# A change to a kernel

A Trainium2 kernel in raw Bass. Each change is traced through the code before it is run; then its result is given, and at the end why.

## The inputs

From the reference program:

~~~python
kernel_name = 'mk_seq_postln_d1_jaxref_r8_1ed4a5'
~~~

The reference program's inputs, by name, type and shape:

~~~text
L0_attn_u: float32 [32, 256, 128]
L0_attn_a_params: float32 [64]
L0_attn_B_w: float32 [128, 128]
L0_attn_C_w: float32 [128, 128]
L0_attn_D: float32 [128]
L0_ffn_router_w: float32 [128, 8]
L0_ffn_router_b: float32 [8]
L0_ffn_sw1: float32 [128, 256]
L0_ffn_sb1: float32 [256]
L0_ffn_sw2: float32 [256, 128]
L0_ffn_sb2: float32 [128]
L0_ffn_rw1: float32 [8, 128, 256]
L0_ffn_rb1: float32 [8, 256]
L0_ffn_rw2: float32 [8, 256, 128]
L0_ffn_rb2: float32 [8, 128]
~~~

## The kernel

This version passes the check below. Parts that the changes do not touch are left out, as marked.

~~~python
from contextlib import ExitStack
import numpy as np
import concourse.bass as bass
from concourse import mybir
F32 = mybir.dt.float32
F32R = mybir.dt.float32r
BF16 = mybir.dt.bfloat16
I32 = mybir.dt.int32
U32 = mybir.dt.uint32
ALU = mybir.AluOpType
ACT = mybir.ActivationFunctionType
AX = mybir.AxisListType.X
P = 128
SEQ = 256
NSEQ = 32
GT = 512
NG = NSEQ * SEQ // GT
TPG = GT // P
SPG = GT // SEQ
E = 8
K = 2
BLK = 256
NBLK = NG * GT * K // BLK + E
CAP = NG * GT + BLK
NULLS = NBLK - NG * GT * K // BLK
ROW = P + 2
NU = NG * GT // BLK
DEPTH = 4
EARLY = NU // 2
HB = 2
HID = HB * P
B2 = 2 * HID + HB * P
B1 = B2 + P
WROW = B1 + HB
PT = 2 * TPG
QG = 4
QT = QG * TPG
SMALL, BIG = 8, 8 + E + 1
W_DONE = 5
TAB = 10 + 8 * 5
MOMENTS, RSQRT, ROUTE, SLOT = 3, 11, 15, 2
EPS = 1e-5
PEEL = 8
LAST = 14
def shape_constants():
# ... lines 46 to 63 left out
    key = np.tile(E - np.arange(E), (P, 1))
    row01 = np.zeros((P, 2))
    row01[0, 0] = row01[1, 1] = 1
    before = np.triu(np.ones((P, P)), 1)
    start = np.tile(np.arange(E) * CAP, (P, 1))
    blocks = np.tile(np.arange(NBLK), (P, 1))
# ... lines 70 to 79 left out
    pads = np.zeros(((E + NULLS) * BLK, ROW), np.float32)
    pads[:, P + 1] = NG * GT * K + np.arange(len(pads))
    return consts, pads, where
def build(nc, consts, pads, u, a_params, B_w, C_w, D, router_w, router_b, sw1, sb1, sw2, sb2, rw1, rb1, rw2, rb2, out):
    where = shape_constants()[2]
    NCONST = where["meta"][0]
    x_d = u.rearrange("b s d -> (b s) d").rearrange("(g t p) d -> g p t d", p=P, t=TPG)
    out_d = out.rearrange("b s d -> (b s) d").rearrange("(g t p) d -> g p t d", p=P, t=TPG)
    xs_d = nc.dram_tensor("slot_rows", (E * CAP + NULLS * BLK, ROW), F32).ap()
    ys_d = nc.dram_tensor("results", (NG * GT * K + (E + NULLS) * BLK, P), F32).ap()
    y_d = ys_d[0:NG * GT * K, :].rearrange("(g t p k) d -> g p t (k d)", p=P, t=TPG, k=K)
    with ExitStack() as ctx:
        def sb(name, shape, dt=F32):
            return ctx.enter_context(nc.sbuf_tensor(name, shape, dt))
        def sem(name):
            return ctx.enter_context(nc.semaphore(name))
        def sems(name, n=2):
            return [sem(f"{name}{i}") for i in range(n)]
        bank = [ctx.enter_context(nc.psum_tensor(f"bank{i}", [P, 512], F32)) for i in range(8)]
        ps_xT, ps_b1, ps_b2, ps_x1T, ps_lg, ps_rank = bank[0], bank[1], bank[2], bank[3], bank[4], bank[7]
# ... lines 100 to 102 left out
        def const(name):
            return cst[:, where[name][0]:where[name][1]]
# ... lines 105 to 124 left out
        before = sb("before", [P, P], BF16)
        allones = sb("allones", [P, P], BF16)
        wall = sb("wall", [P, E + 1, WROW])
        wshared = sb("wshared", [P, WROW], F32R)
        onesf = sb("onesf", [2, P])
        ones2 = sb("ones2", [2, P], F32R)
        xg = [sb(f"xg{i}", [P, TPG, P]) for i in range(2)]
        uT = [sb(f"uT{i}", [P, GT]) for i in range(2)]
        scan = sb("scan", [P, 3 * GT])
        z1, z2, run = (scan[:, i * GT:(i + 1) * GT] for i in range(3))
        hh = [sb(f"hh{i}", [P, HB, GT]) for i in range(2)]
        hc = [hh[i][:, 0, :] for i in range(2)]
        hs = [hh[i][:, 1, :] for i in range(2)]
        x1b = [sb(f"x1b{i}", [P, TPG, P]) for i in range(2)]
        xr_hi = [sb(f"xr_hi{i}", [P, GT], F32R) for i in range(2)]
        xr_lo = [sb(f"xr_lo{i}", [P, GT], F32R) for i in range(2)]
        st = sb("st", [P, TPG, 6])
        mt = sb("mt", [P, 3, TPG])
# ... lines 143 to 155 left out
        chosen = sb("chosen", [P, PT + 1, E], BF16)
        rank = sb("rank", [P, PT, E])
        hrank = sb("hrank", [P, K, PT, E])
        carry = sb("carry", [P, E])
        meta = sb("meta", [P, NG * TPG, K, 2])
        slots = sb("slots", [P, NG * TPG, K])
        pay = [sb(f"pay{i}", [P, TPG, K, ROW]) for i in range(2)]
        sidx = [sb(f"sidx{i}", [P, TPG, K], U32) for i in range(2)]
        X1 = sb("X1", [P, NG * TPG, P])
        b2f = X1[0:2, NG * TPG - 10:NG * TPG - 1, :]
        b2h = X1[0:2, NG * TPG - 20:NG * TPG - 11, :]
        b1r = X1[0:(E + 1) * HB, NG * TPG - 1, :]
        x1_hi = sb("x1_hi", [P, NG * GT], F32R)
        x1_lo = sb("x1_lo", [P, NG * GT], F32R)
        bt = sb("bt", [1, 6, E])
        bti = sb("bti", [1, E], I32)
        bcmp = scan[0:1, 0:2 * NBLK * E].rearrange("p (k n e) -> p k n e", k=2, e=E)
        bsum = sb("bsum", [1, 4, NBLK])
        btab = sb("btab", [1, 2, NBLK], I32)
        pad_at = sb("pad_at", [1, E], I32)
        xs = [scan[:, i * 2 * ROW:(i + 1) * 2 * ROW].rearrange("p (j c) -> p j c", j=2) for i in range(DEPTH)]
        wb = [sb(f"wb{i}", [P, WROW], F32R)[:, :] for i in range(DEPTH)]
        xt_hi = [xr_hi[i][:, 0:BLK] for i in range(2)]
        xt_lo = [xr_lo[i][:, 0:BLK] for i in range(2)]
        hid = [hh[i][:, 0, :].rearrange("p (b n) -> p b n", b=HB) for i in range(2)]
        hid_s = hh[0][:, 1, :].rearrange("p (b n) -> p b n", b=HB)
        yo = [xg[i // 2][:, i % 2 * 2:i % 2 * 2 + 2, :] for i in range(DEPTH)]
        yidx = [sb(f"yidx{i}", [P, 2], U32) for i in range(DEPTH)]
        wrow = pay[0][:, :, :, :].rearrange("p t k c -> p (t k c)")[:, 0:NBLK * 4].rearrange("p (n j c) -> p n j c", j=2, c=2)
        yb = [pay[i][:, :, :, :].rearrange("p t k c -> p (t k c)")[:, 0:TPG * K * P] for i in range(2)]
        spare = wall[:, :, :].rearrange("p e c -> p (e c)")
        total = [spare[:, i * GT:(i + 1) * GT].rearrange("p (t d) -> p t d", d=P) for i in range(2 * QG)]
        ysum = [x1b[i][:, :, :] for i in range(2)]
        st2 = cosT[:, 0:QT * 6].rearrange("p (t c) -> p t c", c=6)
        mt2 = sinT[:, 0:3 * QT].rearrange("p (c t) -> p c t", c=3)
        rsq2 = sinT[:, 3 * QT:6 * QT].rearrange("p (c t) -> p c t", c=3)
        mean2, veps2 = sinT[:, 6 * QT:7 * QT], sinT[:, 7 * QT:8 * QT]
        rstd2 = [sb(f"rstd2_{i}", [P, QT]) for i in range(2)]
        nbias2 = [sb(f"nbias2_{i}", [P, QT]) for i in range(2)]
        small_in, w_in, null_in = sem("small_in"), sem("w_in"), sem("null_in")
        x_in, x1_kept, hi_kept, lo_kept = sems("x_in"), sems("x1_kept"), sems("hi_kept"), sems("lo_kept")
        scattered = sems("scattered")
        set_pe, set_act, set_dve, w_parts, b2_step, tab = (
            sem(n) for n in ("set_pe", "set_act", "set_dve", "w_parts", "b2_step", "tab"))
        xT_ps, uT_sb, b_ps, z_sb, run_sb, rot_sb, r_ps = (
            sem(n) for n in ("xT_ps", "uT_sb", "b_ps", "z_sb", "run_sb", "rot_sb", "r_ps"))
        stats, moment, rsqrt, rstd_sb, x1_sb, x1T_ps, hi_sb, lo_sb = (
            sem(n) for n in ("stats", "moment", "rsqrt", "rstd_sb", "x1_sb", "x1T_ps", "hi_sb", "lo_sb"))
        lg_ps, lg_sb, lmax, lgs_sb, ex_sb, route, rank_ps, rank_sb, slot_step, slot_sb, pay_sb = (
            sem(n) for n in ("lg_ps", "lg_sb", "lmax", "lgs_sb", "ex_sb", "route", "rank_ps", "rank_sb",
                             "slot_step", "slot_sb", "pay_sb"))
        table, pads_in, shared_in = sem("table"), sem("pads_in"), sem("shared_in")
        xs_in, wb_in = sems("xs_in", DEPTH), sems("wb_in", DEPTH)
        xsT_ps, xt_hi_sb, xt_lo_sb, h_ps, h_sb, y_ps, y_sb, wrow_sb = (
            sem(n) for n in ("xsT_ps", "xt_hi_sb", "xt_lo_sb", "h_ps", "h_sb", "y_ps", "y_sb", "wrow_sb"))
        y_out = sems("y_out", DEPTH)
        sh_ps, sh_sb, sy_ps, sum_sb = (sem(n) for n in ("sh_ps", "sh_sb", "sy_ps", "sum_sb"))
        yb_in = sems("yb_in")
        ysum_sb, total_sb, stats2, moment2, rsqrt2, norm2, out_sb, out_done = (
            sem(n) for n in ("ysum_sb", "total_sb", "stats2", "moment2", "rsqrt2", "norm2", "out_sb", "out_done"))
        keep_go, fetch_go, scatter_go, put_go = (sem(n) for n in ("keep_go", "fetch_go", "scatter_go", "put_go"))
        block = ctx.enter_context(nc.Block())
        def pipeline(eng, step):
            for i in range(-1, PEEL):
                step(i, i % 2)
            with eng.Fori(PEEL, LAST - 1, 2) as i:
                step(i, 0)
                step(i + 1, 1)
            for i in range(LAST, NG + 6):
                step(i, i % 2)
        def is_first(g, n=1):
            return isinstance(g, int) and g < n
        def group(i, lag):
            g = i - lag
            return g if not isinstance(g, int) or 0 <= g < NG else None
        def reused(eng, s, g, depth, each=1):
            if not is_first(g, depth):
                eng.wait_ge(s, (g - (depth - 1)) * each)
        def slot_count(g, v, depth=2):
            return (g - v) * (16 // depth) + 16
        def free_slot(eng, s, g, v, each=1, depth=2):
            if not is_first(g, depth):
                eng.wait_ge(s, slot_count(g - depth, v, depth) * each)
        def tile(a, n):
            return a[:, bass.ds(n, 1), :].rearrange("p o d -> p (o d)")
        def w1_part(w, low, b):
            return w[:, low * HID + b * P:low * HID + (b + 1) * P]
        def w2_block(w, b):
            return w[:, 2 * HID + b * P:2 * HID + (b + 1) * P].bitcast(F32)
        def bias2(w):
            return w[0:2, B2:B2 + P]
        def bias1(w, b):
            return w[:, B1 + b:B1 + b + 1].bitcast(F32)
        def blocks(eng, step):
            for n in range(DEPTH):
                step(n, n, EARLY)
            with eng.Fori(1, NU - EARLY) as k:
                for q in range(DEPTH):
                    step(k * DEPTH + q, q, k + EARLY)
            for n in range(DEPTH * (NU - EARLY), NBLK):
                step(n, n % DEPTH, None)
        @block.sync
        def _(sp):
# ... lines 259 to 266 left out
            for g in range(2):
                sp.dma_start(xg[g][:, :, :], x_d[g]).then_inc(x_in[g], 16)
            big = [(wall[:, 0:E, HID:2 * HID], rw1.rearrange("e d h -> d e h")), (wall[:, E, HID:2 * HID], sw1),
                   (b1r[0:E * HB, :], rb1.rearrange("e (b h) -> (e b) h", b=HB)),
                   (b1r[E * HB:, :], sb1.rearrange("(b h) -> b h", b=HB)),
                   (b2f[0:1, 0:E, :], rb2.unsqueeze(0)), (b2f[1:2, 0:E, :], rb2.unsqueeze(0)),
                   (b2f[0:1, E, :], sb2.unsqueeze(0)), (b2f[1:2, E, :], sb2.unsqueeze(0))]
            for e in range(E + 1):
                src = sw2 if e == E else rw2[e]
                big.append((wall[:, e, 2 * HID:2 * HID + HB * P].rearrange("p (b d) -> p b d", b=HB),
                            src.rearrange("(b h) d -> h b d", b=HB)))
            assert len(big) == BIG
# ... lines 279 to 281 left out
            def step(i, v):
                g = group(i, -2)
                if g is not None and not is_first(g, 2):
                    sp.wait_ge(xT_ps, g - 1)
                    sp.dma_start(xg[v][:, :, :], x_d[bass.ds(g, 1)].rearrange("o p t d -> (o p) t d")).then_inc(x_in[v], 16)
                g = group(i, 2)
                if g is not None:
                    sp.wait_ge(x1_sb, g + 1)
                    if isinstance(g, int) and g == PEEL - 3:
                        sp.wait_ge(w_parts, W_DONE)
                        sp.wait_ge(set_pe, 4)
                    sp.dma_start(X1[:, bass.ds(g * TPG, TPG), :], x1b[v][:, :, :]).then_inc(x1_kept[v], 16)
                g = group(i, 3)
                if g is not None:
                    w = 1 - v
                    sp.wait_ge(hi_sb, g + 1)
                    sp.dma_start(x1_hi[:, bass.ds(g * GT, GT)].bitcast(F32), xr_hi[w][:, :].bitcast(F32)).then_inc(hi_kept[w], 16)
                    sp.wait_ge(lo_sb, g + 1)
                    sp.sem_inc(keep_go, 1)
                    sp.dma_start(x1_lo[:, bass.ds(g * GT, GT)].bitcast(F32), xr_lo[w][:, :].bitcast(F32)).then_inc(lo_kept[w], 16)
            pipeline(sp, step)
            sp.wait_ge(w_parts, W_DONE)
            sp.dma_start(wshared[:, :].bitcast(F32), wall[:, E, :]).then_inc(shared_in, 16)
            sp.wait_ge(table, 1)
            for e in range(E):
                at = sp.value_load(pad_at[0:1, e:e + 1], min_val=e * CAP, max_val=(e + 1) * CAP - BLK)
                sp.dma_start(xs_d[bass.ds(at, BLK), :], pads[e * BLK:(e + 1) * BLK, :]).then_inc(pads_in, 16)
            for v in range(2):
                sp.wait_ge(scattered[v], TPG * K * NG * 8)
            sp.wait_ge(pads_in, E * 16)
            sp.wait_ge(null_in, 16)
            sp.wait_ge(table, 2)
            def fetch(n, q, s):
                row = sp.value_load(btab[0:1, 0, bass.ds(n, 1)], min_val=0, max_val=E * CAP + (NULLS - 1) * BLK)
                e = sp.value_load(btab[0:1, 1, bass.ds(n, 1)], min_val=0, max_val=E - 1)
                reused(sp, xsT_ps, n, DEPTH)
                reused(sp, wrow_sb, n, DEPTH)
                sp.sem_inc(fetch_go, 1)
                sp.dma_start(xs[q], xs_d[bass.ds(row, BLK), :].rearrange("(j p) c -> p j c", p=P)).then_inc(xs_in[q], 16)
                reused(sp, h_sb, n, DEPTH)
                reused(sp, y_ps, n, DEPTH)
                sp.sem_inc(fetch_go, 1)
                sp.dma_start(wb[q].bitcast(F32), wall[:, bass.ds(e, 1), :].rearrange("p o c -> p (o c)")).then_inc(wb_in[q], 16)
            blocks(sp, fetch)
            for q in range(DEPTH):
                sp.wait_ge(y_out[q], 2 * NBLK * 16 // DEPTH)
            def fetch_y(g, v):
                reused(sp, ysum_sb, g, 2)
                sp.dma_start(yb[v].rearrange("p (t c) -> p t c", t=TPG), y_d[bass.ds(g, 1)].rearrange("o p t c -> (o p) t c")).then_inc(yb_in[v], 16)
            def store(g):
                sp.wait_ge(out_sb, g + 1)
                sp.dma_start(out_d[g], total[g % (2 * QG)]).then_inc(out_done, 16)
            for g in range(NG):
                fetch_y(g, g % 2)
                if g >= QG:
                    store(g - QG)
            for g in range(NG - QG, NG):
                store(g)
            sp.wait_ge(out_done, NG * 16)
        @block.tensor
        def _(pe):
            mm = pe.matmul
            pe.wait_ge(small_in, SMALL * 16)
            mm(ps_b1[:, 0:1], const("omega")[0:63, :], apar[0:63, :], start=True, stop=True).then_inc(set_pe, 1)
            mm(ps_b2[:, 0:P], bw[:, :], const("to_basis"), start=True, stop=True)
            mm(ps_b2[:, P:2 * P], bw[:, :], const("to_turned"), start=True, stop=True)
            pe.transpose(ps_b2[:, 2 * P:3 * P], cw[:, :], ident).then_inc(set_pe, 1)
            pe.wait_ge(set_act, 1)
            mm(ps_x1T[:, 0:P], const("from_basis"), cwT[:, :], start=True, stop=True)
            mm(ps_x1T[:, P:2 * P], const("from_turned"), cwT[:, :], start=True, stop=True).then_inc(set_pe, 1)
            pe.wait_ge(w_in, BIG * 16)
            pe.transpose(ps_lg[:, 0:(E + 1) * HB], b1r[:, :], ident[0:(E + 1) * HB, 0:(E + 1) * HB]).then_inc(set_pe, 1)
            def step(i, v):
                w = 1 - v
                g = group(i, 0)
                if g is not None:
                    pe.wait_ge(uT_sb, g + 1)
                    if is_first(g):
                        pe.wait_ge(set_act, 2)
                        pe.wait_ge(tab, 2)
                    reused(pe, z_sb, g, 1)
                    mm(ps_b1[:, :], g1T[:, :], uT[v][:, :], start=True, stop=True)
                    mm(ps_b2[:, :], g2T[:, :], uT[v][:, :], start=True, stop=True).then_inc(b_ps, 1)
                g = group(i, 1)
                if g is not None:
                    pe.wait_ge(rot_sb, g + 1)
                    if is_first(g):
# ... lines 369 to 371 left out
                    for t in range(TPG):
                        c = slice(t * P, (t + 1) * P)
                        mm(ps_r[w][:, c], hc[w][:, c], m1T[:, :], start=True, stop=False)
                        mm(ps_r[w][:, c], hs[w][:, c], m2T[:, :], start=False, stop=False)
# ... lines 376 to 378 left out
                if g is not None:
# ... lines 380 to 386 left out
                    for t in range(TPG):
                        c = slice(t * P, (t + 1) * P)
                        o = ps_lg[:, (w * TPG + t) * E:(w * TPG + t + 1) * E]
                        mm(o, xr_hi[w][:, c], rw_hi[:, :], start=True, stop=False)
# ... lines 391 to 394 left out
                if g is not None:
# ... lines 396 to 400 left out
                    for t in range(TPG):
                        last = pe.transpose(ps_x1T[:, t * P:(t + 1) * P], x1b[v][:, t, :], ident)
                    last.then_inc(x1T_ps, 1)
                g = group(i, -1)
                if g is not None:
                    pe.wait_ge(x_in[w], slot_count(g, w))
                    reused(pe, uT_sb, g, 1)
                    for t in range(TPG):
# ... lines 409 to 426 left out
            def split3(o, w, b, xh, xl):
                mm(o, w1_part(w, 0, b), xh, start=True, stop=False)
                mm(o, w1_part(w, 1, b), xh, start=False, stop=False)
                return mm(o, w1_part(w, 0, b), xl, start=False, stop=True)
            def second(ps, h, w):
                for j in range(BLK // P):
                    o = ps[:, j * P:(j + 1) * P]
                    mm(o, ones2[:, :], bias2(w), start=True, stop=False)
                    for b in range(HB):
                        last = mm(o, h[:, b, j * P:(j + 1) * P], w2_block(w, b), start=False, stop=b == HB - 1)
                return last
            def turn(n, q):
                pe.wait_ge(xs_in[q], slot_count(n, q, DEPTH))
                reused(pe, xt_hi_sb, n, 2)
                reused(pe, xt_lo_sb, n, 2)
                for j in range(2):
                    last = pe.transpose(ps_t[q % 2][:, j * P:(j + 1) * P], xs[q][:, j, 0:P], ident)
                last.then_inc(xsT_ps, 1)
            def first_layer(n, q):
                v = q % 2
                pe.wait_ge(wb_in[q], slot_count(n, q, DEPTH))
                pe.wait_ge(xt_hi_sb, n + 1)
                pe.wait_ge(xt_lo_sb, n + 1)
                reused(pe, h_sb, n, 2)
                for b in range(HB):
                    last = split3(ps_h[v][:, b * BLK:(b + 1) * BLK], wb[q], b, xt_hi[v], xt_lo[v])
                last.then_inc(h_ps, 1)
            def second_layer(n, q):
                pe.wait_ge(h_sb, n + 1)
                reused(pe, y_sb, n, 2)
                second(ps_y[q % 2], hid[q % 2], wb[q]).then_inc(y_ps, 1)
            def shared_first(s):
                reused(pe, sh_sb, s, 1)
                c = bass.ds(s * BLK, BLK)
                for b in range(HB):
                    last = split3(ps_sh[:, b * BLK:(b + 1) * BLK], wshared[:, :], b, x1_hi[:, c], x1_lo[:, c])
                last.then_inc(sh_ps, 1)
            def shared_second(s):
                pe.wait_ge(sh_sb, s + 1)
                reused(pe, sum_sb, s, 1)
                second(ps_sy, hid_s, wshared[:, :]).then_inc(sy_ps, 1)
            def step(n, q, s):
                if not isinstance(n, int) or n + 1 < NBLK:
                    turn(n + 1, (q + 1) % DEPTH)
                first_layer(n, q)
                if not is_first(n):
                    second_layer(n - 1, (q - 1) % DEPTH)
                if s is not None and q == 0:
                    shared_first(s)
                if s is not None and q == 2:
                    shared_second(s)
            shared_first(0)
            with pe.Fori(1, EARLY) as s:
                shared_first(s)
                shared_second(s - 1)
# ... lines 482 to 486 left out
        def _(pool):
            pool.wait_ge(small_in, SMALL * 16)
            pool.tensor_copy(rw_hi[:, :], rw[:, :]).then_inc(w_parts, 1)
            pool.wait_ge(w_parts, 1)
            pool.tensor_tensor(rw_lo[:, :], rw[:, :], rw_hi[:, :].bitcast(F32), ALU.subtract).then_inc(w_parts, 1)
            pool.memset(onesf[:, :], 1.0).then_inc(w_parts, 1)
            pool.memset(wall[:, :, B2:B2 + P], 0.0).then_inc(w_parts, 1)
            pool.wait_ge(w_in, BIG * 16)
            pool.wait_ge(w_parts, 4)
            pool.tensor_copy(ones2[:, :], onesf[:, :])
            pool.tensor_copy(wall[:, :, 0:HID].bitcast(F32R), wall[:, :, HID:2 * HID])
            pool.tensor_copy(b2h[:, :, :].bitcast(F32R), b2f[:, :, :]).then_inc(b2_step, 1)
            pool.wait_ge(b2_step, 1)
            lo = wall[:, :, HID:2 * HID]
            pool.tensor_tensor(lo.bitcast(F32R), lo, wall[:, :, 0:HID], ALU.subtract)
            pool.tensor_tensor(b2f[:, :, :], b2f[:, :, :], b2h[:, :, :], ALU.subtract).then_inc(b2_step, 1)
            pool.wait_ge(b2_step, 2)
            pool.tensor_scalar(b2f[:, :, :], b2f[:, :, :], row1[0:2, :], None, ALU.mult)
            pool.tensor_scalar(b2h[:, :, :], b2h[:, :, :], row0[0:2, :], None, ALU.mult).then_inc(b2_step, 1)
            pool.wait_ge(b2_step, 3)
            pool.wait_ge(w_parts, 4)
            pool.tensor_tensor(wall[0:2, :, B2:B2 + P].bitcast(F32R), b2h[:, :, :], b2f[:, :, :], ALU.add).then_inc(w_parts, 1)
            def scatter(g, v):
                pool.wait_ge(pay_sb, g + 1)
                pool.sem_inc(scatter_go, 1)
                for t in range(TPG):
                    for k in range(K):
                        pool.indirect_dma_start(xs_d, bass.IndirectOffsetOnAxis(ap=sidx[v][:, t, k:k + 1], axis=0),
                                                pay[v][:, t, k, :], None).then_inc(scattered[v], 16)
            with pool.Fori(0, NG - 1, 2) as g:
                scatter(g, 0)
                scatter(g + 1, 1)
            def put(n, q):
                pool.wait_ge(y_sb, n + 1)
                pool.sem_inc(put_go, 1)
                for j in range(2):
                    pool.indirect_dma_start(ys_d, bass.IndirectOffsetOnAxis(ap=yidx[q][:, j:j + 1], axis=0),
                                            yo[q][:, j, :], None).then_inc(y_out[q], 16)
            with pool.Fori(0, NBLK // DEPTH) as k:
                for q in range(DEPTH):
                    put(k * DEPTH + q, q)
            def choices(g, v):
                pool.wait_ge(yb_in[v], slot_count(g, v))
                reused(pool, total_sb, g, 2)
                y = yb[v].rearrange("p (t k d) -> p t k d", k=K, d=P)
                pool.tensor_tensor(ysum[v], y[:, :, 0, :], y[:, :, 1, :], ALU.add).then_inc(ysum_sb, 1)
            choices(0, 0)
            choices(1, 1)
            with pool.Fori(2, NG - 1, 2) as g:
                choices(g, 0)
                choices(g + 1, 1)
        @block.scalar
        def _(act):
            act.wait_ge(set_pe, 2)
            act.copy(cwT[:, :], ps_b2[:, 2 * P:3 * P]).then_inc(set_act, 1)
            act.copy(g1T[:, :], ps_b2[:, 0:P])
            act.copy(g2T[:, :], ps_b2[:, P:2 * P]).then_inc(set_act, 1)
            act.wait_ge(set_pe, 3)
            act.copy(m1T[:, :], ps_x1T[:, 0:P])
            act.copy(m2T[:, :], ps_x1T[:, P:2 * P]).then_inc(set_act, 1)
            act.wait_ge(set_pe, 4)
            act.copy(wall[:, :, B1:B1 + HB], ps_lg[:, 0:(E + 1) * HB].rearrange("p (e b) -> p e b", b=HB)).then_inc(set_act, 1)
            def step(i, v):
                w = 1 - v
                g = group(i, 2)
                if g is not None:
                    act.wait_ge(x1T_ps, g + 1)
                    reused(act, lg_ps, g, 2)
                    free_slot(act, hi_kept[v], g, v)
                    act.copy(xr_hi[v][:, :], ps_x1T[:, :]).then_inc(hi_sb, 1)
                g = group(i, -1)
                if g is not None:
                    act.wait_ge(xT_ps, g + 1)
                    reused(act, r_ps, g, 2)
                    act.copy(uT[w][:, :], ps_xT[:, :]).then_inc(uT_sb, 1)
                g = group(i, 6)
                if g is not None:
                    act.wait_ge(slot_sb, g + (2 - v))
                    act.wait_ge(x1_kept[v], slot_count(g, v))
                    free_slot(act, scattered[v], g, v, TPG * K)
                    c = bass.ds(g * TPG, TPG)
                    act.copy(pay[v][:, :, :, 0:P], X1[:, c, :].unsqueeze(2).to_broadcast([P, TPG, K, P]))
                    act.copy(pay[v][:, :, :, P:ROW], meta[:, c, :, :])
                    act.copy(sidx[v][:, :, :], slots[:, c, :]).then_inc(pay_sb, 1)
                g = group(i, 4) if v == 0 else None
# ... lines 572 to 577 left out
                if g is not None:
# ... lines 579 to 581 left out
                    for t in range(TPG):
                        last = act.activation(x1b[w][:, t, :], ps_r[w][:, t * P:(t + 1) * P], ACT.Identity,
                                              bias=nbias[w][:, t:t + 1], scale=rstd[w][:, t:t + 1])
                    last.then_inc(x1_sb, 1)
            pipeline(act, step)
# ... lines 587 to 589 left out
                act.wait_ge(hi_kept[v], NG * 8)
            def step(n, q, s):
                if not isinstance(n, int) or n + 1 < NBLK:
                    high(n + 1, (q + 1) % 2)
                hidden(n, q)
                if s is not None and q == 0:
                    shared_hidden(s)
            def shared_hidden(s):
                act.wait_ge(sh_ps, s + 1)
                reused(act, sy_ps, s, 1)
                for b in range(HB):
                    last = act.activation(hid_s[:, b, :], ps_sh[:, b * BLK:(b + 1) * BLK], ACT.Gelu, bias=bias1(wshared[:, :], b))
                last.then_inc(sh_sb, 1)
            def high(n, v):
                act.wait_ge(xsT_ps, n + 1)
                reused(act, h_ps, n, 2)
                act.copy(xt_hi[v], ps_t[v][:, 0:BLK]).then_inc(xt_hi_sb, 1)
            def hidden(n, q):
                v = q % 2
                act.wait_ge(h_ps, n + 1)
                reused(act, y_ps, n, 2)
                for b in range(HB):
                    last = act.activation(hid[v][:, b, :], ps_h[v][:, b * BLK:(b + 1) * BLK], ACT.Gelu, bias=bias1(wb[q], b))
                last.then_inc(h_sb, 1)
            shared_hidden(0)
            with act.Fori(1, EARLY) as s:
                shared_hidden(s)
            high(0, 0)
            blocks(act, step)
            for q in range(NG // QG):
                v = q % 2
                act.wait_ge(norm2, q + 1)
                for r in range(QG):
                    for t in range(TPG):
                        x = total[v * QG + r][:, t, :]
                        c = slice(r * TPG + t, r * TPG + t + 1)
                        last = act.activation(x, x, ACT.Identity, bias=nbias2[v][:, c], scale=rstd2[v][:, c])
                    last.then_inc(out_sb, 1)
        @block.vector
        def _(dve):
            T = dve.tensor_tensor
            def linker(s, inc=1):
                n = [0]
                def link(base, ins):
                    n[0] += inc
                    ins.then_inc(s, inc)
                    dve.wait_ge(s, base + n[0])
                return link, n
            link, links = linker(tab)
            dve.wait_ge(small_in, SMALL * 16)
            link(0, dve.tensor_scalar(lam[:, 7:8], dcol[:, :], 1.0, None, ALU.add))
            dve.tensor_scalar(skip[:, :], ident, lam[:, 7:8], None, ALU.mult)
            dve.tensor_copy(before[:, :], const("before"))
            dve.memset(allones[:, :], 1.0)
            dve.memset(chosen[:, PT, :], 0.0)
            dve.tensor_copy(carry[:, :], const("start")).then_inc(set_dve, 1)
            dve.wait_ge(set_pe, 1)
            link(0, dve.tensor_copy(lam[:, 2:3], ps_b1[:, 0:1]))
            link(0, T(lam[:, 3:4], lam[:, 2:3], lam[:, 2:3], ALU.mult))
            link(0, dve.tensor_scalar(lam[:, 4:5], lam[:, 3:4], 1.0, None, ALU.add))
            link(0, dve.reciprocal(lam[:, 5:6], lam[:, 4:5]))
            link(0, dve.tensor_scalar(lam[:, 6:7], lam[:, 3:4], -1.0, 1.0, ALU.mult, ALU.add))
            link(0, T(lam[:, 0:1], lam[:, 6:7], lam[:, 5:6], ALU.mult))
            link(0, dve.tensor_scalar(lam[:, 6:7], lam[:, 2:3], -2.0, None, ALU.mult))
            link(0, T(lam[:, 1:2], lam[:, 6:7], lam[:, 5:6], ALU.mult))
            dve.memset(cosT[:, 0:1], 1.0)
            link(0, dve.memset(sinT[:, 0:1], 0.0))
            n = 1
            while n < SEQ:
# ... lines 659 to 663 left out
                link(0, dve.scalar_tensor_tensor(out=sinT[:, n:2 * n], in0=sinT[:, 0:n], scalar=c,
                                                 in1=tmpT[:, 1, 0:n], op0=ALU.mult, op1=ALU.add))
                T(lam[:, 2:3], s, s, ALU.mult)
                link(0, T(lam[:, 3:4], c, s, ALU.mult))
# ... lines 668 to 675 left out
            def seqs(a):
                return a.rearrange("p (s t) -> p s t", s=SPG)
            def moments(s, g, st, m, mean, veps):
                link, n = linker(s)
                base = g * MOMENTS
                me, mo, qe, qo = st[:, :, 1], st[:, :, 4], st[:, :, 2], st[:, :, 5]
                T(m[:, 0, :], me, mo, ALU.add)
                T(m[:, 1, :], me, mo, ALU.subtract)
                link(base, T(m[:, 2, :], qe, qo, ALU.add))
                dve.tensor_scalar(mean[:, :], m[:, 0, :], 0.5, None, ALU.mult)
                dve.tensor_scalar(m[:, 2, :], m[:, 2, :], 1.0 / P, EPS, ALU.mult, ALU.add)
                link(base, dve.scalar_tensor_tensor(out=m[:, 1, :], in0=m[:, 1, :], scalar=0.25, in1=m[:, 1, :],
                                                    op0=ALU.mult, op1=ALU.mult))
                link(base, T(veps[:, :], m[:, 1, :], m[:, 2, :], ALU.add))
                assert n[0] == MOMENTS
            def reciprocal_root(s, g, x, t, y):
                link, n = linker(s)
                base = g * RSQRT
                link(base, dve.tensor_scalar(t[:, 0, :].bitcast(I32), x.bitcast(I32), 1, None, ALU.logical_shift_right))
                link(base, dve.tensor_scalar(t[:, 1, :].bitcast(I32), t[:, 0, :].bitcast(I32), -1.0, float(0x5F3759DF), ALU.mult, ALU.add))
                for k in range(3):
                    link(base, T(t[:, 0, :], t[:, 1, :], t[:, 1, :], ALU.mult))
                    link(base, dve.scalar_tensor_tensor(out=t[:, 2, :], in0=t[:, 0, :], scalar=-0.5, in1=x, op0=ALU.mult, op1=ALU.mult))
                    o = y if k == 2 else t[:, 1, :]
                    link(base, dve.scalar_tensor_tensor(out=o, in0=t[:, 2, :], scalar=1.5, in1=t[:, 1, :], op0=ALU.add, op1=ALU.mult))
                assert n[0] == RSQRT
            def step(i, v):
                w = 1 - v
                g = group(i, 0)
                if g is not None:
# ... lines 706 to 709 left out
                    for q in range(SPG):
                        c = slice(q * SEQ, (q + 1) * SEQ)
                        last = dve.tensor_tensor_scan(run[:, c], z1[:, c], z2[:, c], 0.0, op0=ALU.add, op1=ALU.add)
                    last.then_inc(run_sb, 1)
                    dve.wait_ge(run_sb, g + 1)
# ... lines 715 to 725 left out
                if g is not None:
                    dve.wait_ge(lg_ps, g + 2)
                    T(lg[:, :, :], ps_lg[:, 0:PT * E].rearrange("p (t e) -> p t e", e=E),
                      rbias[:, :].unsqueeze(1).to_broadcast(per_e), ALU.add).then_inc(lg_sb, 2)
                    dve.wait_ge(lg_sb, g + 2)
                    dve.reduce_max(rc[:, 0, :], lg[:, :, :], AX).then_inc(lmax, 2)
# ... lines 732 to 735 left out
                if g is not None:
                    dve.wait_ge(r_ps, g + 1)
                    for t in range(TPG):
                        last = dve.bn_stats(st[:, t, :], ps_r[w][:, t * P:(t + 1) * P])
                    last.then_inc(stats, 1)
                    dve.wait_ge(stats, g + 1)
# ... lines 742 to 747 left out
                if g is not None:
# ... lines 749 to 751 left out
                    def over_e(a):
                        return a.unsqueeze(2).to_broadcast(per_e)
# ... lines 754 to 757 left out
                    def largest(p, top, best, mask):
                        link(base, dve.reduce_max(top, p, AX))
                        link(base, T(eq[:, 0, :, :], p, over_e(top), ALU.is_equal))
                        link(base, T(eq[:, 1, :, :], eq[:, 0, :, :], keys, ALU.mult))
                        link(base, dve.reduce_max(best, eq[:, 1, :, :], AX))
                        link(base, T(mask, eq[:, 1, :, :], over_e(best), ALU.is_equal))
                    largest(pr[:, :, :], rc[:, 3, :], rc[:, 5, :], hot[:, 0, :, :])
                    link(base, dve.scalar_tensor_tensor(out=pr2[:, :, :], in0=hot[:, 0, :, :], scalar=-2.0, in1=pr[:, :, :],
                                                        op0=ALU.mult, op1=ALU.add))
                    largest(pr2[:, :, :], rc[:, 4, :], rc[:, 6, :], hot[:, 1, :, :])
                    if not is_first(g, 2):
                        dve.wait_ge(rank_ps, g)
                    dve.tensor_copy(meta[:, bass.ds(g * TPG, PT), :, 0].rearrange("p t k -> p k t"), rc[:, 3:5, :])
                    link(base, T(chosen[:, 0:PT, :], hot[:, 0, :, :], hot[:, 1, :, :], ALU.add))
                    assert n[0] == 2 * ROUTE
                g = group(i, 5) if v else None
                if g is not None:
# ... lines 775 to 777 left out
                    ps = ps_rank[:, 0:(PT + 1) * E].rearrange("p (t e) -> p t e", e=E)
                    link(base, T(rank[:, :, :], ps[:, 0:PT, :], carry[:, :].unsqueeze(1).to_broadcast(per_e), ALU.add))
                    T(carry[:, :], ps[:, PT, :], carry[:, :], ALU.add).then_inc(rank_sb, 2)
                    link(base, T(hrank[:, :, :, :], hot[:, :, :, :], rank[:, :, :].unsqueeze(1).to_broadcast([P, K, PT, E]), ALU.mult))
                    assert n[0] == 2 * SLOT
                    dve.reduce_sum(slots[:, bass.ds(g * TPG, PT), :].rearrange("p t k -> p k t"), hrank[:, :, :, :], AX).then_inc(slot_sb, 2)
            pipeline(dve, step)
            link, n = linker(tab)
# ... lines 786 to 789 left out
            link(base, T(cnt, carry[0:1, :], const("start")[0:1, :], ALU.subtract))
            link(base, dve.tensor_scalar(bti[:, :], cnt, float(BLK - 1), None, ALU.add))
            link(base, dve.tensor_scalar(bti[:, :], bti[:, :], 8, None, ALU.logical_shift_right))
            link(base, dve.tensor_copy(nb, bti[:, :]))
            link(base, dve.memset(c, 0.0))
            link(base, dve.tensor_tensor_scan(upto, nb, c, 0.0, op0=ALU.add, op1=ALU.add))
            be = [1, NBLK, E]
            link(base, T(bcmp[:, 0, :, :], const("blocks")[0:1, :].unsqueeze(2).to_broadcast(be),
# ... lines 798 to 802 left out
            link(base, dve.scalar_tensor_tensor(out=btab[:, 0, :], in0=bsum[:, 2, :], scalar=float(BLK), in1=bsum[:, 3, :],
                                                op0=ALU.mult, op1=ALU.add))
            dve.tensor_scalar(btab[:, 1, :], bsum[:, 0, :], float(E - 1), None, ALU.min).then_inc(table, 1)
            for v in range(2):
# ... lines 807 to 811 left out
            def step(n, q, s):
                if not isinstance(n, int) or n + 1 < NBLK:
                    low(n + 1, (q + 1) % DEPTH)
                if not is_first(n):
                    weigh(n - 1, (q - 1) % DEPTH)
                if s is not None and q == 3:
                    add_shared(s)
            def add_shared(s):
                dve.wait_ge(sy_ps, s + 1)
                x = X1[:, bass.ds(s * (BLK // P), BLK // P), :].rearrange("p t d -> p (t d)")
                T(x, ps_sy[:, 0:BLK], x, ALU.add).then_inc(sum_sb, 1)
            def block_rows(n):
                return wrow[:, bass.ds(n, 1), :, :].rearrange("p o j c -> p (o j) c")
            def low(n, q):
                v = q % 2
                dve.wait_ge(xt_hi_sb, n + 1)
                reused(dve, h_ps, n, 2)
                T(xt_lo[v], ps_t[v][:, 0:BLK], xt_hi[v].bitcast(F32), ALU.subtract).then_inc(xt_lo_sb, 1)
                dve.wait_ge(xs_in[q], slot_count(n, q, DEPTH))
                dve.tensor_copy(block_rows(n), xs[q][:, :, P:ROW]).then_inc(wrow_sb, 1)
            def weigh(n, q):
                dve.wait_ge(wrow_sb, n + 1)
                free_slot(dve, y_out[q], n, q, 2, DEPTH)
                dve.tensor_copy(yidx[q][:, :], block_rows(n)[:, :, 1])
                dve.wait_ge(y_ps, n + 1)
                T(yo[q], ps_y[q % 2][:, 0:BLK].rearrange("p (j d) -> p j d", d=P),
                  block_rows(n)[:, :, 0:1].to_broadcast([P, 2, P]), ALU.mult).then_inc(y_sb, 1)
            with dve.Fori(0, EARLY) as s:
                add_shared(s)
            low(0, 0)
            blocks(dve, step)
            weigh(NBLK - 1, (NBLK - 1) % DEPTH)
            dve.wait_ge(sum_sb, NU)
            def quarter(q, v):
                for r in range(QG):
                    g = q * QG + r
                    dve.wait_ge(ysum_sb, g + 1)
                    reused(dve, out_done, g, 2 * QG, 16)
                    T(total[v * QG + r], ysum[r % 2], X1[:, bass.ds(g * TPG, TPG), :], ALU.add).then_inc(total_sb, 1)
                    dve.wait_ge(total_sb, g + 1)
                    for t in range(TPG):
                        last = dve.bn_stats(st2[:, r * TPG + t, :], total[v * QG + r][:, t, :])
                last.then_inc(stats2, 1)
                dve.wait_ge(stats2, q + 1)
                moments(moment2, q, st2, mt2, mean2, veps2)
                reused(dve, out_sb, q, 2, QG)
                reciprocal_root(rsqrt2, q, veps2[:, :], rsq2, rstd2[v][:, :])
                dve.scalar_tensor_tensor(out=nbias2[v][:, :], in0=mean2[:, :], scalar=-1.0, in1=rstd2[v][:, :],
                                         op0=ALU.mult, op1=ALU.mult).then_inc(norm2, 1)
            for q in range(NG // QG):
                quarter(q, q % 2)
_INS = ['L0_attn_u', 'L0_attn_a_params', 'L0_attn_B_w', 'L0_attn_C_w', 'L0_attn_D', 'L0_ffn_router_w', 'L0_ffn_router_b',
        'L0_ffn_sw1', 'L0_ffn_sb1', 'L0_ffn_sw2', 'L0_ffn_sb2', 'L0_ffn_rw1', 'L0_ffn_rb1', 'L0_ffn_rw2', 'L0_ffn_rb2']
_OUTS = [((NSEQ, SEQ, P), 'float32')]
def kernel(**inputs):
    import numpy as _np
    import concourse.bacc as _bacc
    from concourse import mybir as _mybir
    from concourse.bass_utils import run_bass_kernel_spmd as _run
    nc = _bacc.Bacc("TRN2", target_bir_lowering=False, num_devices=1)
    arrays, args = {}, []
    consts, pads, _ = shape_constants()
    for name, a in [("consts", consts), ("pads", pads)] + [(n, inputs[n]) for n in _INS]:
        a = _np.ascontiguousarray(a)
        arrays[f"in_{name}_dram"] = a
        args.append(nc.dram_tensor(f"in_{name}_dram", a.shape, _mybir.dt.from_np(a.dtype), kind="ExternalInput").ap())
    for i, (shape, dtype) in enumerate(_OUTS):
        dt = _mybir.dt.from_np(_np.dtype(dtype))
        args.append(nc.dram_tensor(f"out_{i}_dram", shape, dt, kind="ExternalOutput").ap())
    build(nc, *args)
    r = _run(nc, [arrays], core_ids=[0])
    got = tuple(r.results[0][f"out_{i}_dram"] for i in range(len(_OUTS)))
    return got[0]
~~~

## The check

Each version is built for the chip and then run in the instruction-level simulator with its race detector on. The run must end, and the outputs must be finite and agree with the reference within bounds. A version can fail by a data race, a semaphore race, a deadlock, NaN or inf, wrong values, a read of memory that it has not written, or a refusal by the build. The simulator fills memory that was never written with NaN and refuses most reads of bytes that still belong to an earlier tile.

## Change 1, to the kernel above

~~~diff
--- before.py
+++ after.py
@@ -182,10 +182,9 @@
         yo = [xg[i // 2][:, i % 2 * 2:i % 2 * 2 + 2, :] for i in range(DEPTH)]
         yidx = [sb(f"yidx{i}", [P, 2], U32) for i in range(DEPTH)]
         wrow = pay[0][:, :, :, :].rearrange("p t k c -> p (t k c)")[:, 0:NBLK * 4].rearrange("p (n j c) -> p n j c", j=2, c=2)
-        yb = [pay[i][:, :, :, :].rearrange("p t k c -> p (t k c)")[:, 0:TPG * K * P] for i in range(2)]
-        spare = wall[:, :, :].rearrange("p e c -> p (e c)")
-        total = [spare[:, i * GT:(i + 1) * GT].rearrange("p (t d) -> p t d", d=P) for i in range(2 * QG)]
-        ysum = [x1b[i][:, :, :] for i in range(2)]
+        yb = [(x1_hi, x1_lo)[g // (NG // 2)][:, bass.ts(g % (NG // 2), TPG * K * P)].bitcast(F32)
+              .rearrange("p (t k d) -> p t k d", k=K, d=P) for g in range(NG)]
+        total = [X1[:, g * TPG:(g + 1) * TPG, :] for g in range(NG)]
         st2 = cosT[:, 0:QT * 6].rearrange("p (t c) -> p t c", c=6)
         mt2 = sinT[:, 0:3 * QT].rearrange("p (c t) -> p c t", c=3)
         rsq2 = sinT[:, 3 * QT:6 * QT].rearrange("p (c t) -> p c t", c=3)
@@ -210,7 +209,7 @@
             sem(n) for n in ("xsT_ps", "xt_hi_sb", "xt_lo_sb", "h_ps", "h_sb", "y_ps", "y_sb", "wrow_sb"))
         y_out = sems("y_out", DEPTH)
         sh_ps, sh_sb, sy_ps, sum_sb = (sem(n) for n in ("sh_ps", "sh_sb", "sy_ps", "sum_sb"))
-        yb_in = sems("yb_in")
+        yb_in = sem("yb_in")
         ysum_sb, total_sb, stats2, moment2, rsqrt2, norm2, out_sb, out_done = (
             sem(n) for n in ("ysum_sb", "total_sb", "stats2", "moment2", "rsqrt2", "norm2", "out_sb", "out_done"))
         keep_go, fetch_go, scatter_go, put_go = (sem(n) for n in ("keep_go", "fetch_go", "scatter_go", "put_go"))
@@ -325,18 +324,8 @@
             blocks(sp, fetch)
             for q in range(DEPTH):
                 sp.wait_ge(y_out[q], 2 * NBLK * 16 // DEPTH)
-            def fetch_y(g, v):
-                reused(sp, ysum_sb, g, 2)
-                sp.dma_start(yb[v].rearrange("p (t c) -> p t c", t=TPG), y_d[bass.ds(g, 1)].rearrange("o p t c -> (o p) t c")).then_inc(yb_in[v], 16)
-            def store(g):
-                sp.wait_ge(out_sb, g + 1)
-                sp.dma_start(out_d[g], total[g % (2 * QG)]).then_inc(out_done, 16)
             for g in range(NG):
-                fetch_y(g, g % 2)
-                if g >= QG:
-                    store(g - QG)
-            for g in range(NG - QG, NG):
-                store(g)
+                sp.dma_start(yb[g].rearrange("p t k d -> p t (k d)"), y_d[g]).then_inc(yb_in, 16)
             sp.wait_ge(out_done, NG * 16)
         @block.tensor
         def _(pe):
@@ -525,16 +514,10 @@
             with pool.Fori(0, NBLK // DEPTH) as k:
                 for q in range(DEPTH):
                     put(k * DEPTH + q, q)
-            def choices(g, v):
-                pool.wait_ge(yb_in[v], slot_count(g, v))
-                reused(pool, total_sb, g, 2)
-                y = yb[v].rearrange("p (t k d) -> p t k d", k=K, d=P)
-                pool.tensor_tensor(ysum[v], y[:, :, 0, :], y[:, :, 1, :], ALU.add).then_inc(ysum_sb, 1)
-            choices(0, 0)
-            choices(1, 1)
-            with pool.Fori(2, NG - 1, 2) as g:
-                choices(g, 0)
-                choices(g + 1, 1)
+            pool.wait_ge(sum_sb, NU)
+            for g in range(NG):
+                pool.wait_ge(yb_in, (g + 1) * 16)
+                pool.tensor_tensor(total[g], total[g], yb[g][:, :, 0, :], ALU.add).then_inc(ysum_sb, 1)
         @block.scalar
         def _(act):
             act.wait_ge(set_pe, 2)
@@ -616,15 +599,15 @@
                 shared_hidden(s)
             high(0, 0)
             blocks(act, step)
-            for q in range(NG // QG):
-                v = q % 2
-                act.wait_ge(norm2, q + 1)
-                for r in range(QG):
-                    for t in range(TPG):
-                        x = total[v * QG + r][:, t, :]
-                        c = slice(r * TPG + t, r * TPG + t + 1)
-                        last = act.activation(x, x, ACT.Identity, bias=nbias2[v][:, c], scale=rstd2[v][:, c])
-                    last.then_inc(out_sb, 1)
+            for g in range(NG):
+                act.wait_ge(norm2, g // QG + 1)
+                for t in range(TPG):
+                    c = slice(g % QG * TPG + t, g % QG * TPG + t + 1)
+                    x, v = total[g][:, t, :], g // QG % 2
+                    last = act.activation(x, x, ACT.Identity, bias=nbias2[v][:, c], scale=rstd2[v][:, c])
+                last.then_inc(out_sb, 1)
+                act.wait_ge(out_sb, g + 1)
+                act.dma_start(out_d[g], total[g]).then_inc(out_done, 16)
         @block.vector
         def _(dve):
             T = dve.tensor_tensor
@@ -842,15 +825,15 @@
             blocks(dve, step)
             weigh(NBLK - 1, (NBLK - 1) % DEPTH)
             dve.wait_ge(sum_sb, NU)
-            def quarter(q, v):
+            for q in range(NG // QG):
+                v = q % 2
                 for r in range(QG):
                     g = q * QG + r
                     dve.wait_ge(ysum_sb, g + 1)
-                    reused(dve, out_done, g, 2 * QG, 16)
-                    T(total[v * QG + r], ysum[r % 2], X1[:, bass.ds(g * TPG, TPG), :], ALU.add).then_inc(total_sb, 1)
+                    T(total[g], total[g], yb[g][:, :, 1, :], ALU.add).then_inc(total_sb, 1)
                     dve.wait_ge(total_sb, g + 1)
                     for t in range(TPG):
-                        last = dve.bn_stats(st2[:, r * TPG + t, :], total[v * QG + r][:, t, :])
+                        last = dve.bn_stats(st2[:, r * TPG + t, :], total[g][:, t, :])
                 last.then_inc(stats2, 1)
                 dve.wait_ge(stats2, q + 1)
                 moments(moment2, q, st2, mt2, mean2, veps2)
@@ -858,8 +841,6 @@
                 reciprocal_root(rsqrt2, q, veps2[:, :], rsq2, rstd2[v][:, :])
                 dve.scalar_tensor_tensor(out=nbias2[v][:, :], in0=mean2[:, :], scalar=-1.0, in1=rstd2[v][:, :],
                                          op0=ALU.mult, op1=ALU.mult).then_inc(norm2, 1)
-            for q in range(NG // QG):
-                quarter(q, q % 2)
 _INS = ['L0_attn_u', 'L0_attn_a_params', 'L0_attn_B_w', 'L0_attn_C_w', 'L0_attn_D', 'L0_ffn_router_w', 'L0_ffn_router_b',
         'L0_ffn_sw1', 'L0_ffn_sb1', 'L0_ffn_sw2', 'L0_ffn_sb2', 'L0_ffn_rw1', 'L0_ffn_rb1', 'L0_ffn_rw2', 'L0_ffn_rb2']
 _OUTS = [((NSEQ, SEQ, P), 'float32')]
~~~

### Trace

1. The diff, hunk by hunk.
- Views: `yb` becomes 16 views, 0 to 7 in `x1_hi` and 8 to 15 in `x1_lo`; `total` becomes 16 slices of `X1`; `spare` and `ysum` go.
- `yb_in`: two semaphores become one.
- Sync: `fetch_y`, `store` and their waits go; 16 loads `y_d[g]` to `yb[g]` are issued in a row, each adding 16 to `yb_in`.
- GpSimd: one wait on `sum_sb`, then 16 in-place adds of choice 0 into `total[g]`, each adding 1 to `ysum_sb`.
- Scalar: the normalisation runs per g, waits for its own `out_sb`, then issues the store, adding 16 to `out_done`.
- Vector: choice 1 is added in place; the `out_done` wait goes; `quarter` is inlined.

2. Sizes. NG = 8192/512 = 16, TPG = 4, NU = 32, EARLY = 16, NBLK = 64 + 8 = 72. One `yb` view is TPG\*K\*P = 1024 columns. `bass.ts(g % 8, 1024)` ends at column 8192, the width of both `x1_hi` and `x1_lo`. `total[15]` covers rows 60 to 63 of X1's 64. Everything is in bounds. No buffer is added. F32R views are bitcast to F32, and both DMA sides are F32 of shape [128, 4, 256].

3. Are `x1_hi` and `x1_lo` dead when the loads overwrite them? Their last reader is `shared_first(31)`, at n = 60, q = 0, k = 15 in `blocks`. Before the loads, Sync waits `y_out[q] >= 2 * NBLK * 16 // DEPTH` = 576 for each q, which is 18 blocks of two scatters at 16 each. Block 71's scatter waits `y_sb` >= 72, and that multiply waits `y_ps` >= 72, which is incremented by TensorE's second layer of block 71. That matmul is issued after the one reading `x1_hi` in block 60, and the Trainium skill's TensorE page states that matmuls start and complete in program order. The reads are finished. The copies that filled the two buffers precede those reads; the wait for the low half lies partly in lines left out.

4. Are the results in DRAM complete? 576 is the full total on each of the four `y_out` semaphores, so every scatter has landed. The y rows come from the same `ys_d` as before.

5. Is X1 complete before GpSimd adds to it? `add_shared` adds `ps_sy` into X1 and increments `sum_sb`, 32 times in all. GpSimd waits `sum_sb` >= 32, so X1 is ready and each `total[g]` holds x1 plus the shared expert. The loads go elsewhere. The ScalarE reads of X1 that fill `pay` precede scattering and everything after it. The small-weight views `b1r`, `b2f` and `b2h` were consumed before the main loop overwrote them.

6. Do GpSimd and VectorE collide in `total[g]`? g = 0: GpSimd writes rows 0 to 3 and raises `ysum_sb` to 1; VectorE waits 1, adds choice 1, raises `total_sb` to 1, waits for it, then runs `bn_stats`. g = 7: both counts are 8. g = 15: both are 16. GpSimd may be ahead on g+1, a disjoint slice of X1 and of `yb`. It never needs another core's partitions, as all operands start at partition 0. Both adds read and write identical addresses of X1, and `tensor_tensor` has no mode that splits the range across ports. Operands are SBUF only, so GpSimd is allowed. VectorE's read of `yb[g]` follows the load through GpSimd's wait. The sum is x1 + shared + y0 + y1, the same terms in another order.

7. Does removing the `out_done` wait expose a slot? It protected an eight-slot ring. There are now 16 distinct slices, each normalised and stored once. No reuse remains.

8. `rstd2` and `nbias2` keep two slots. At q = 2 VectorE still executes `reused(dve, out_sb, q, 2, QG)`, meaning `out_sb` >= 4, after ScalarE finished the four groups of quarter 0. At q = 3 it waits for 8, after quarter 1. ScalarE waits `norm2` >= `g // QG + 1`: 1 for g = 0 to 3, 4 for g = 12 to 15. `total[g]` was written on VectorE before `norm2`, and `bn_stats` reads finished before `stats2`. These counts are correct.

9. The store: `last.then_inc(out_sb, 1)`, then `act.wait_ge(out_sb, g + 1)`, then the DMA on ScalarE's own hardware queue. In-order ScalarE completion covers the other 15 activations, four per t-group, and the wait covers the last. Sync waits `out_done` >= 256, exactly 16 stores. Only the total is tested, so store completion order is immaterial.

10. Any circular wait? Loads need only the block phase. GpSimd needs `sum_sb` and loads; VectorE needs GpSimd and, for q >= 2, earlier ScalarE output; ScalarE needs `norm2`. Sync issues all loads before its final wait. No cycle.

11. `yb_in` is the suspect. All 16 loads may be in flight on one semaphore, and GpSimd waits for 16, 32 up to 256. Can load 1's increments meet load 0's wait? The DMA page says two transfers in flight sharing one semaphore can satisfy a threshold before the earlier one has landed; on silicon this is a genuine hazard. Only the last wait, 256, is a full total. The old form kept at most one load in flight per semaphore.

12. Does the check's detector treat transfers from one issuing queue as unordered? The printed lines give indirect evidence. Before the change, VectorE at g = 8 waits `out_done` >= 16 while stores 4 to 7, all issued by Sync on that one semaphore, may be in flight; store 1 waits only `out_sb` >= 2, never store 0's completion. That wait is there to protect slot 0 of `total`, and the version is accepted. A detector refusing such intermediate counts should have refused it. The new loads have equal shape, one issuer and one queue, hence the same structure. This is not proof: the per-slot semaphores elsewhere suggest caution, and the chip page gives no FIFO completion.

13. Weighing: addresses, counts, reuse and arithmetic close. The riskiest new access is GpSimd's read of `yb[g]`, covered by `pool.wait_ge(yb_in, (g + 1) * 16)`, which is sound if same-queue loads are taken in order, as the accepted `out_done` count suggests. The forecast is a pass, with a semaphore race on `yb_in` as the main alternative.

Verdict before the run: it passes the check (chance of passing: 60 in 100).

### Result

The version failed with a semaphore race.

~~~text
SemaphoreRace: Pool (I-2282) waits for semaphore $172 yb_in >= 16, which can be met by SP (I-990) (incremented it to 16) and also by SP (I-998) (incremented it to 144): on hardware the wait may pass after either.
~~~

## Trying a fix

Step 11 found it. Pool's first `yb_in` wait, for 16, is met by load 0 (`I-990`, to 16) or load 8 (`I-998`, to 144 = 9 * 16), both SP's. Each load needs its own semaphore, which keeps all 16 loads free to be in flight.

~~~diff
--- before.py
+++ after.py
@@ -210,5 +210,5 @@
         y_out = sems("y_out", DEPTH)
         sh_ps, sh_sb, sy_ps, sum_sb = (sem(n) for n in ("sh_ps", "sh_sb", "sy_ps", "sum_sb"))
-        yb_in = sem("yb_in")
+        yb_in = sems("yb_in", NG)
         ysum_sb, total_sb, stats2, moment2, rsqrt2, norm2, out_sb, out_done = (
             sem(n) for n in ("ysum_sb", "total_sb", "stats2", "moment2", "rsqrt2", "norm2", "out_sb", "out_done"))
@@ -326,5 +326,5 @@
                 sp.wait_ge(y_out[q], 2 * NBLK * 16 // DEPTH)
             for g in range(NG):
-                sp.dma_start(yb[g].rearrange("p t k d -> p t (k d)"), y_d[g]).then_inc(yb_in, 16)
+                sp.dma_start(yb[g].rearrange("p t k d -> p t (k d)"), y_d[g]).then_inc(yb_in[g], 16)
             sp.wait_ge(out_done, NG * 16)
         @block.tensor
@@ -517,5 +517,5 @@
             pool.wait_ge(sum_sb, NU)
             for g in range(NG):
-                pool.wait_ge(yb_in, (g + 1) * 16)
+                pool.wait_ge(yb_in[g], 16)
                 pool.tensor_tensor(total[g], total[g], yb[g][:, :, 0, :], ALU.add).then_inc(ysum_sb, 1)
         @block.scalar
~~~

Each wait now asks for the full 16 of a semaphore that only its own load raises, so no other load can meet it. The risk is 15 more semaphores: `yb_in` was number 172 and 12 follow it, so numbering likely ends near 199, under 256. `out_done` is awaited only at its full 256. A hidden race on `X1` or the reused halves remains possible but looks ordered by `sum_sb` and `y_out`. Chance of passing: 88 in 100.

The patched version passed the check.

The run confirms the cure: each load raises its own semaphore and GpSimd waits for that semaphore's full 16; the version was not run on a chip. No order is added beyond load g before add g, and all 16 loads may still be in flight. The price is 15 more semaphores. The pass does not show their last number, which stays an estimate. No other printed place needs mending, as `out_done` is tested only at its full total.

## Why change 1 failed

The deciding rule is on the Trainium skill's DMA page: a DMA's engines finish independently, so while several DMAs on one semaphore are in flight together, a count below their full total does not show whose bytes landed. Before the change, two semaphores and `reused(sp, ysum_sb, g, 2)` made load g wait until load g - 2 had been summed. On a chip, GpSimd, and VectorE behind `ysum_sb`, could add old `x1_hi` or `x1_lo` bytes.

The trace in hindsight. Step 11 found the hazard and the rule; step 12 argued it away. It took the accepted wait `reused(dve, out_done, g, 2 * QG, 16)` as a precedent for 16 loads on one semaphore. The structures differ. At g = 8 VectorE has first waited `ysum_sb` >= 9, which needs load 8 landed, and Sync issued load 8 after stores 0 to 3, all of them on 16 engines; by the DMA page each engine's increment lands after that engine's earlier writes, so stores 0 to 3 were done before the `out_done` wait. The loads have nothing like it: no wait that GpSimd has passed before its first `yb_in` wait shows load 0 done, and any other load can raise the count by then; load 8 is the rival named.

Step 13's condition, loads "taken in order", contradicts the completion rule that step 11 had cited. Step 6 leaned on the same count: below 256, GpSimd's wait did not show that load g had landed, so VectorE's read of `yb[g]` was not covered either.

The acceptance of `out_done` also settles nothing about a chip. The patched version lacks that VectorE wait and tests `out_done` only at 256.

Step 9 miscounts: each g has TPG = 4 activations, so the last one has three predecessors, not 15.

To carry over. When a change issues several DMAs ahead on one semaphore, list every increment that can arrive before each intermediate wait. An increment that the wait does not count is safe if it is ordered after the wait, or after the increments that the wait counts; if it is ordered after neither, the threshold does not show which transfer landed. An accepted wait elsewhere is a precedent for the check only if its increments are ordered in the same way, and it is no evidence about a chip.
